# A change to a kernel

A Trainium2 kernel in raw Bass. Each change is traced through the code before it is run; then its result is given, and at the end why.

## The inputs

From the reference program:

~~~python
kernel_name = 'mk_seq_preln_d1_jaxref_r8_3473b1'
~~~

The reference program's inputs, by name, type and shape:

~~~text
L0_attn_tokens: float32 [16, 256, 128]
L0_attn_Wqg: float32 [128, 1280]
L0_attn_Wkv: float32 [128, 1280]
L0_attn_Wout: float32 [1024, 128]
L0_ffn_gate_kernel: float32 [128, 16]
L0_ffn_gate_bias: float32 [16]
L0_ffn_w_gate: float32 [16, 128, 64]
L0_ffn_w_up: float32 [16, 128, 64]
L0_ffn_w_down: float32 [16, 64, 128]
L0_ffn_sw_gate: float32 [128, 128]
L0_ffn_sw_up: float32 [128, 128]
L0_ffn_sw_down: float32 [128, 128]
~~~

## The kernel

This version passes the check below. Parts that the changes do not touch are left out, as marked.

~~~python
import math
from contextlib import ExitStack
import concourse.bass as bass
from concourse import mybir
F32 = mybir.dt.float32
F32R = mybir.dt.float32r
I32 = mybir.dt.int32
ALU = mybir.AluOpType
ACT = mybir.ActivationFunctionType
AX = mybir.AxisListType
P = 128
EPS_LN = 1e-5
INV_EPS = 1e12
MIN_NORM2 = 1e-24
RSQRT_MAGIC = 1597463007.0
SCALE = 2.5
SENTINEL = -2.0e38
def kernel_body(nc, tokens, Wqg, Wkv, Wout, gate_kernel, gate_bias,
                               w_gate, w_up, w_down, sw_gate, sw_up, sw_down, out):
    B, N, D = tokens.shape
    E, _, M = w_gate.shape
    T = N // P
    DV = 64
    H = Wout.shape[0] // DV
    DK = Wqg.shape[1] // H - DV
    NP = H // 2
    EC = E // 2
    FC = EC + 1
    NG = 4
    EG = E // NG
    TOP_K = 4
    HK = H * DK
    HV = H * DV
    SLOTS = NP
    assert D == P and T == 2 and DK == 16 and 2 * M == P and 2 * DV == P and H == E == 16 and FC == 9
    SKIP = ("-", "skip", 0)
    FILL = [
        [("F", "lg", 0), ("D", "y2", 0), ("D", "y2", 1)],
        [("N", "ones", 0), ("F", "gu", 0), ("P", "g", 0), ("N", "nT", 0), ("F", "gu", 1)],
        [("F", "gu", 2), ("P", "g", 1), ("F", "gu", 3), ("F", "gu", 4)],
        [("P", "g", 2), ("F", "gu", 5), ("F", "cT", 0), ("F", "gu", 6), ("O", "rT", 0)],
        [("O", "rB", 0), ("O", "rB", 1), ("F", "gu", 7), ("O", "rB", 2), ("L", "xT", 0), ("O", "rB", 3), ("P", "g", 3),
         ("F", "gu", 8)],
        [("O", "y", 0), ("L", "qk", 0), ("O", "y", 1), ("F", "cB", 0)],
        [("L", "qk", 1), ("L", "v", 0), ("F", "cB", 1), ("L", "v", 1), SKIP],
        [("L", "v", 2), ("F", "cB", 2), ("L", "v", 3), ("F", "cB", 3), ("O", "x2T", 0), SKIP],
    ]
    ENDS = {
        B: [
            [("F", "lg", 0), ("N", "ones", 0), ("D", "y2", 0), ("N", "nT", 0), ("D", "y2", 1), ("F", "gu", 0), ("F", "gu", 1),
             ("F", "gu", 2), ("O", "rT", 0), ("F", "gu", 3), ("O", "rB", 0), ("O", "rB", 1), ("F", "gu", 4), ("O", "rB", 2),
             ("F", "gu", 5), ("O", "rB", 3), ("F", "gu", 6), ("O", "y", 0), ("O", "y", 1), ("F", "cT", 0), ("F", "gu", 7),
             ("F", "gu", 8), ("F", "cB", 0), ("O", "x2T", 0), ("F", "cB", 1), ("F", "cB", 2), ("F", "cB", 3), SKIP],
        ] + [[]] * (SLOTS - 1),
        B + 1: [
            [("F", "lg", 0), ("F", "gu", 0), ("D", "y2", 0), ("D", "y2", 1), ("F", "gu", 1), ("F", "gu", 2), ("F", "gu", 3),
             ("F", "cT", 0), ("F", "gu", 4), ("F", "cB", 0), ("F", "gu", 5), ("F", "cB", 1), ("F", "gu", 6), ("F", "cB", 2),
             ("F", "gu", 7), ("F", "cB", 3), ("F", "gu", 8), SKIP, SKIP, SKIP],
        ] + [[]] * (SLOTS - 1),
    }
    def fill(s):
        return ENDS.get(s, FILL)
    def order(s):
        return [job for slot in fill(s) for job in slot]
    assert all(len(plan) == SLOTS and sum(len(slot) for slot in plan) % 4 == 0 for plan in (FILL, *ENDS.values()))
    OFFSET = {"L": 2, "P": 1, "N": 1, "A": 0, "O": -1, "F": -2, "D": -3}
    JOBS = {"xT": 1, "qk": 2, "v": 4, "g": 4, "ones": 1, "nT": 1, "rT": 1, "rB": 4, "y": 2,
            "x2T": 1, "lg": 1, "gu": FC, "cT": 1, "cB": 4, "y2": 2}
    def stages(s):
        on = {k for k, d in OFFSET.items() if k != "N" and 0 <= s + d < B}
        return on | {"N"} if on & {"P", "O"} else on
    FIRST_STEP, LAST_STEP = -2, B + 2
    with ExitStack() as ctx:
        def sb(name, shape, dt=F32):
            return ctx.enter_context(nc.sbuf_tensor(name, shape, dt))
        def sem(name):
            return ctx.enter_context(nc.semaphore(name))
# ... lines 78 to 92 left out
        RAW = 2 * (HK + HV) + 2 * FC * P
# ... lines 94 to 98 left out
        x_in = [sb(f"x_in{q}", [P, T, D]) for q in range(2)]
        x_res = [sb(f"x_res{q}", [P, T, D]) for q in range(2)]
        xn = sb("xn", [P, T, D])
        xh, xl = ([sb(f"{name}{q}", [P, N], F32R) for q in range(2)] for name in ("xh", "xl"))
# ... lines 103 to 105 left out
        qk_rows = [nc.dram_tensor(f"qk_rows{q}", [2 * 2 * NP * 2 * DK, N], F32, kind="Internal").ap() for q in range(2)]
# ... lines 107 to 122 left out
        st1, mv1 = sb("st1", [P, T, 6]), sb("mv1", [P, T, 2])
        st2, mv2 = sb("st2", [P, T, 6]), sb("mv2", [P, T, 2])
        minus_half = sb("minus_half", [P, 1])
        var1, rstd1 = sb("var1", [P, T]), sb("rstd1", [P, T])
        var2, rstd2 = sb("var2", [P, T]), sb("rstd2", [P, T])
        NS = T * H
# ... lines 129 to 132 left out
        rk2, vs = sb("rk2", [P, T, H]), sb("vs", [P, T, H])
        rq2 = [sb(f"rq2_{q}", [P, T, H]) for q in range(2)]
        nn, th, pairs = sb("nn", [P, T * H]), sb("th", [P, T * E]), sb("pairs", [P, T * NG, 6])
        sc, gsum, gt = sb("sc", [P, T * E]), sb("gsum", [P, T * NG]), sb("gt", [P, T, NG, NG])
        rank = sb("rank", [P, T * NG])
        EB = E + 8
# ... lines 139 to 142 left out
        ps_s = [ctx.enter_context(nc.psum_tensor(f"ps_s{k}", [P, 512], F32)) for k in range(2)]
        ps_a = ctx.enter_context(nc.psum_tensor("ps_a", [P, 512], F32))
        ps_d = ctx.enter_context(nc.psum_tensor("ps_d", [P, 512], F32))
        ps_f = [ctx.enter_context(nc.psum_tensor(f"ps_f{k}", [P, 512], F32)) for k in range(4)]
        def scratch(at, shape):
            n = math.prod(shape)
            flat = ps_d[:, at:at + n]
            if len(shape) == 1:
                return flat
            names = "abc"[:len(shape)]
            return flat.rearrange(f"p ({' '.join(names)}) -> p {' '.join(names)}", **dict(zip(names[1:], shape[1:])))
        roots, n_too = scratch(0, [NS + T * H]), scratch(64, [T * H])
        rnv, rn2 = roots[:, 0:NS].rearrange("p (t h) -> p t h", t=T), roots[:, NS:]
        bound, scales = scratch(96, [T * H]), scratch(128, [T, H])
        rstd_seen = {1: scratch(160, [T]), 2: scratch(162, [T])}
        bias_too, sc_too = scratch(176, [E]), scratch(192, [T * E])
        gsum_too, den = scratch(224, [T * NG]), scratch(232, [T])
        eq, comb = scratch(240, [T, NG, NG]), scratch(272, [T, E])
        repl = scratch(304, [T, EB])
        bank = {}
        def place_banks(s):
            bank.clear()
            bank.update({job[1:]: ps_f[n % 4] for n, job in enumerate(order(s)) if job != SKIP})
        x_loaded, x_back = ([sem(f"{name}{q}") for q in range(2)] for name in ("x_loaded", "x_back"))
        w_loaded = [sem(f"w_loaded{k}") for k in range(4)]
        c_loaded = sem("c_loaded")
        out_stored = sem("out_stored")
        consts_pool, consts_dve = sem("consts_pool"), sem("consts_dve")
        w_hi, w_lo = sem("w_hi"), sem("w_lo")
        done = {k: sem(f"{k}_done") for k in JOBS}
        read = {k: sem(f"{k}_read") for k in JOBS}
        scores_done, values_done = sem("scores_done"), sem("values_done")
        relu_done, probs_done = sem("relu_done"), sem("probs_done")
        a2_done, aw_done = sem("a2_done"), sem("aw_done")
        ln1_ready, xh_ready, rstd1_ready, rstd2_ready = sem("ln1_ready"), sem("xh_ready"), sem("rstd1_ready"), sem("rstd2_ready")
        qk_squared = sem("qk_squared")
        qk_stored, qk_loaded = [sem(f"qk_stored{q}") for q in range(2)], [sem(f"qk_loaded{q}") for q in range(2)]
        sums_done, vs_ready, v_normed = sem("sums_done"), sem("vs_ready"), sem("v_normed")
        gate_ready = sem("gate_ready")
        n_ready, tanh_n, r_ready = sem("n_ready"), sem("tanh_n"), sem("r_ready")
        ln2_ready, x2h_ready = sem("ln2_ready"), sem("x2h_ready")
# ... lines 184 to 188 left out
        def run_flat(step):
            for s in range(FIRST_STEP, LAST_STEP + 1):
                place_banks(s)
                step(s, s % 2, stages(s), s)
        def wait(eng, semaphore, value):
            if not isinstance(value, int) or value > 0:
                eng.wait_ge(semaphore, value)
        def broadcast(ap, shape, at):
            return ap.unsqueeze(at).broadcast_to(shape)
        QK_LOADS = 12 * 16
        def squares_at(j):
            return sq[:, (j % 2) * 512:(j % 2 + 1) * 512]
        @block.sync
        def _(sp):
            def load_x(b, q):
                sp.dma_start(x_in[q][:], tokens[b].rearrange("(t p) d -> p t d", p=P)).then_inc(x_loaded[q], 16)
            load_x(0, 0)
            sp.dma_start(big[:, 0:HK + HV], Wqg).then_inc(w_loaded[0], 16)
# ... lines 207 to 220 left out
            def store_qk(b, q):
                wait(sp, qk_loaded[q], (b - q) * (QK_LOADS // 2))
                rows = qk_rows[q].rearrange("(l p) n -> p l n", p=P)
                sp.dma_start(rows, qk_parts[:].rearrange("p l a c n -> p (l a c) n").bitcast(F32))\
                  .then_inc(qk_stored[q], 16)
            def load_qk(q):
                rows = qk_rows[q].rearrange("(l a k e d) n -> l a e d k n", l=2, a=2, e=2, d=DK)
                both = qk_rows[q].rearrange("(l m e d) n -> l e d m n", l=2, e=2, d=DK)
                for e in range(2):
                    for slot in range(4):
# ... lines 231 to 235 left out
                        else:
                            sp.dma_start(dst[:, 0], rows[lq, 0, e]).then_inc(qk_loaded[q], 16)
                            sp.dma_start(dst[:, 1], rows[lk, 1, e]).then_inc(qk_loaded[q], 16)
            def step(s, q, on, at):
                if "D" in on:
                    sp.wait_ge(read["y2"], (s - 2) * 2)
                    sp.dma_start(out[s - 3].rearrange("(t p) d -> p t d", p=P), o_sb[:])\
                      .then_inc(out_stored, 16)
                if "A" in on:
                    wait(sp, read["y"], 2 * (s - 1))
                    sp.dma_start(x_res[q][:], tokens[s].rearrange("(t p) d -> p t d", p=P)).then_inc(x_back[q], 16)
                if "L" in on:
                    b = s + 2
                    if b + 2 < B:
                        sp.wait_ge(ln1_ready, b + 1)
                        load_x(b + 2, q)
                    sp.wait_ge(read["qk"], 2 * b + 2)
                    store_qk(b, q)
                    sp.wait_ge(qk_stored[q], (b - q) * 8 + 16)
                    wait(sp, scores_done, 16 * (b - 1))
                    load_qk(q)
            for s in range(FIRST_STEP, LAST_STEP + 1):
# ... lines 258 to 260 left out
        def _(pool):
            n = [0]
            def built(ins):
                n[0] += 1
                ins.then_inc(consts_pool, 1)
                pool.wait_ge(consts_pool, n[0])
# ... lines 267 to 279 left out
                                         pattern=[[-2, 2], [-32, 4], [-1, 2]], channel_multiplier=1))
                view = pick[:, H:3 * H].rearrange("p (c j) -> p c j", j=8)
                built(pool.affine_select(out=view, in_=view, compare_op=ALU.not_equal, fill=1.0, base=-8,
                                         pattern=[[-32, 4], [-1, 8]], channel_multiplier=1))
                built(pool.memset(head16[:], 1.0))
                built(pool.affine_select(out=head16[:], in_=head16[:], compare_op=ALU.is_ge, fill=0.0, base=8 * DK,
                                         pattern=[[-DK, 32]], channel_multiplier=1))
                built(pool.affine_select(out=head16[:], in_=head16[:], compare_op=ALU.is_ge, fill=0.0, base=DK - 1 - 8 * DK,
                                         pattern=[[DK, 32]], channel_multiplier=-1))
            def root(dst, src, ready):
                pool.tensor_tensor(dst[:], src[:], minus_half[:].broadcast_to([P, T]), ALU.pow).then_inc(ready, 1)
            def step(s, q, on, at):
                for k in range(SLOTS):
                    if "A" in on:
                        for h in (2 * k, 2 * k + 1):
                            wait(pool, values_done, 8 * s + (h - 4) // 2 + 1)
                            pool.wait_ge(relu_done, 16 * s + h + 1)
                            pool.tensor_tensor(p[h % 4][:], r[h % 2][:], r[h % 2][:], ALU.mult).then_inc(probs_done, 1)
                    if k == 1 and "L" in on:
                        pool.wait_ge(ch_l, 3 * (s + 3))
                        root(rstd1, var1, rstd1_ready)
                    if k == 1 and at == FIRST_STEP:
                        tables()
                    if k == 6 and "O" in on:
                        pool.wait_ge(ch_n, 3 * s)
                        root(rstd2, var2, rstd2_ready)
                    if "P" in on:
                        b = s + 1
                        if k in (4, 5, 6, 7):
                            t, half = divmod(k - 4, 2)
                            pool.wait_ge(vs_ready, b + 1)
                            pool.wait_ge(read["v"], 4 * b + k - 3)
                            view = v[b % 3][:, t, half * 512:(half + 1) * 512].rearrange("p (h d) -> p h d", d=DV)
                            scale = vs[:, t, half * NP:(half + 1) * NP]
                            pool.tensor_tensor(view, view, broadcast(scale, [P, NP, DV], 2), ALU.mult)\
                                .then_inc(v_normed, 1)
            run_flat(step)
        @block.tensor
        def _(pe):
            pe.wait_ge(consts_pool, 3)
            weights = {"qk": 2, "v": 3, "g": 4, "gu": 6, "lg": 7, "y": 7, "y2": 7}
            def three(dst, stat, mov):
                pe.matmul(dst, stat[0], mov[0], start=True, stop=False)
                pe.matmul(dst, stat[0], mov[1], start=False, stop=False)
                return pe.matmul(dst, stat[1], mov[0], start=False, stop=True)
            def filler(stage, kind, j, s, q, on, at):
                b = s + OFFSET[stage]
                ps = bank[(kind, j)]
                pb = 1 - q
                xb = q if stage == "L" else pb
                if at < 3 and kind in weights:
                    pe.wait_ge(w_lo, weights[kind])
                tok = [slice(t * P, (t + 1) * P) for t in range(T)]
                if kind == "xT":
                    pe.wait_ge(ln1_ready, b + 1)
                    for t in range(T):
                        last = pe.transpose(ps[:, tok[t]], xn[:, t, :], ident[:])
                elif kind == "qk":
                    if j == 0:
                        pe.wait_ge(xh_ready, b + 1)
                        pe.wait_ge(read["xT"], b + 1)
                    for c in range(2):
                        cols = slice(j * HK + c * P, j * HK + (c + 1) * P)
                        last = three(ps[:, c * N:(c + 1) * N], (wqk[0][:, cols], wqk[1][:, cols]), (xh[xb][:], xl[xb][:]))
                elif kind == "v":
                    half = slice((j % 2) * 512, (j % 2 + 1) * 512)
                    last = three(ps[:, :], (xh[xb][:, tok[j // 2]], xl[xb][:, tok[j // 2]]), (wv[0][:, half], wv[1][:, half]))
                elif kind == "g":
                    for c in range(2):
                        cols = slice((2 * j + c) * P, (2 * j + c + 1) * P)
                        last = three(ps[:, c * N:(c + 1) * N], (wg[0][:, cols], wg[1][:, cols]), (xh[xb][:], xl[xb][:]))
                elif kind == "ones":
                    sums = []
                    if "O" in on:
                        pe.wait_ge(a2_done, 8 * (s - 1) + 8)
                        for a in range(2):
                            sums.append([(ones32[:, a, :], a2[:, 4 * a + c, :]) for c in range(4)])
                    if "P" in on:
                        pe.wait_ge(qk_squared, 2 * (s + 1) + 2)
                        sums.append([(head16[:], qk_sq[:, c // 2, c % 2, :]) for c in range(4)])
                    for i, tiles in enumerate(sums):
                        for c, (which, squared) in enumerate(tiles):
                            last = pe.matmul(ps[32 * c:32 * c + 32, 0:N], which, squared,
                                             start=(i == 0), stop=(i == len(sums) - 1))
                elif kind == "nT":
                    pe.wait_ge(read["ones"], b + 1)
                    for t in range(T):
                        last = pe.matmul(ps[:, t * 3 * H:(t + 1) * 3 * H], n2row[:, tok[t]], pick[:],
                                         start=True, stop=True)
                elif kind in ("rT", "cT"):
                    pe.wait_ge(r_ready if kind == "rT" else c_ready, b + 1)
                    src = rs if kind == "rT" else cs
                    for t in range(T):
# ... lines 373 to 398 left out
                else:
                    pe.wait_ge(read["cB"], 4 * b + 4)
                    for c in range(FC):
                        if c == EC:
                            pe.wait_ge(read["gu"], FC * b + FC)
                        last = pe.matmul(ps[:, 0:D], it[:, c, tok[j]], wdown[:, c, :],
                                         start=(c == 0), stop=(c == FC - 1))
                last.then_inc(done[kind], 1)
            def wait_for_bank(n, s, at):
                m, d = n - 4, 0
                while True:
# ... lines 410 to 417 left out
                    m -= 4
                wait(pe, read[kind], (s + d + OFFSET[stage]) * JOBS[kind] + j + 1)
            def scores(b, q, k):
                if k == 0:
                    pe.wait_ge(qk_loaded[q], (b - q) * (QK_LOADS // 2) + QK_LOADS)
                for t in range(T):
                    for e in range(2):
                        if t == 0:
                            wait(pe, relu_done, 16 * b + 2 * k + e - 1)
                        rows = slice(64 * e, 64 * e + 64)
                        last = pe.matmul(ps_s[e][:, t * N:(t + 1) * N],
                                         qkt[q][rows, 1, k, t * P:(t + 1) * P], qkt[q][rows, 0, k, :],
                                         start=True, stop=True)
                        if t == T - 1:
                            last.then_inc(scores_done, 1)
            def step(s, q, on, at):
                if at == FIRST_STEP + 1:
                    pe.wait_ge(consts_pool, 12)
                    pe.wait_ge(consts_dve, 3)
                n = 0
                for k in range(SLOTS):
# ... lines 439 to 448 left out
                    if "A" in on:
                        wait(pe, aw_done, 8 * s + k)
                        if k == 0:
                            pe.wait_ge(v_normed, 4 * s + 4)
# ... lines 453 to 463 left out
        def _(act):
# ... lines 465 to 470 left out
            def heads(w, c):
                return w.rearrange("p (h c) -> p h c", c=c)
            act.activation(heads(wqk[0][:, 0:HK], DK), gq[:, :, 0:DK], ACT.Copy).then_inc(w_hi, 1)
            act.wait_ge(w_loaded[3], 16)
            act.activation(heads(wqk[0][:, HK:2 * HK], DK), kv[:, :, 0:DK], ACT.Copy).then_inc(w_hi, 1)
            def value_weights():
                act.activation(heads(wv[0][:], DV), kv[:, :, DK:], ACT.Copy).then_inc(w_hi, 1)
                act.activation(heads(wg[0][:], DV), gq[:, :, DK:], ACT.Copy).then_inc(w_hi, 1)
                act.wait_ge(consts_dve, 3)
            def expert_weights():
                act.wait_ge(w_loaded[1], 32)
                act.activation(weg[0][:], big[:, base:base + FC * P], ACT.Copy).then_inc(w_hi, 1)
                act.wait_ge(w_loaded[2], 32)
                act.activation(weu[0][:], big[:, base + FC * P:base + 2 * FC * P], ACT.Copy).then_inc(w_hi, 1)
            def gates(j, s, q):
                b = s + 1
                dst = wt[1 - q][:, 2 * j:2 * j + 2, :]
                act.wait_ge(read["g"], 4 * b + j + 1)
                act.activation(dst, dst, ACT.Tanh).then_inc(gate_ready, 1)
            def evacuate(stage, kind, j, s, q):
                b = s + OFFSET[stage]
                pq = 1 - q
                ps = bank[(kind, j)]
                count = b * JOBS[kind] + j + 1
                if kind == "xT":
                    wait(act, done["g"], 4 * (b - 1))
                    act.wait_ge(done[kind], count)
                    act.activation(xh[q][:], ps[:, 0:N], ACT.Copy).then_inc(xh_ready, 1)
                elif kind == "qk":
                    wait(act, qk_stored[pq], (b - pq) * 8 + 8)
                    act.wait_ge(done[kind], count)
                    whole = ps[:].rearrange("p (c n) -> p c n", n=N)
                    act.activation(qk_parts[:, 0, j, :, :], whole, ACT.Copy)
                    wait(act, done["ones"], b)
                    act.activation(qk_sq[:, j, :, :], whole, ACT.Square).then_inc(qk_squared, 1)
                elif kind == "v":
                    if j == 0:
                        wait(act, values_done, 8 * (b - 2))
                    act.wait_ge(done[kind], count)
                    act.activation(v[b % 3][:, j // 2, (j % 2) * 512:(j % 2 + 1) * 512], ps[:], ACT.Copy)
                    wait(act, sums_done, 4 * b + j - 1)
                    act.activation(squares_at(j), ps[:], ACT.Square).then_inc(read[kind], 1)
                elif kind == "g":
                    if j == 0:
                        wait(act, aw_done, 8 * (b - 1))
                    act.wait_ge(done[kind], count)
                    dst = wt[pq][:, 2 * j:2 * j + 2, :]
                    act.activation(dst, ps[:].rearrange("p (c n) -> p c n", n=N), ACT.Silu).then_inc(read[kind], 1)
                elif kind == "ones":
                    act.wait_ge(done[kind], count)
                    act.activation(n2row[:], ps[:, 0:N], ACT.Copy).then_inc(read[kind], 1)
                elif kind in ("rT", "cT"):
                    spread, uses = (rt, "rB") if kind == "rT" else (ct, "cB")
                    wait(act, done[uses], 4 * b)
                    act.wait_ge(done[kind], count)
                    act.activation(spread[0:2 * H, :], ps[0:2 * H, 0:N], ACT.Copy).then_inc(read[kind], 1)
                elif kind == "x2T":
                    wait(act, done["gu"], FC * b)
                    act.wait_ge(done[kind], count)
                    act.activation(x2t, ps[:, 0:N], ACT.Copy)
                    act.activation(x2h[:], ps[:, 0:N], ACT.Copy).then_inc(x2h_ready, 1)
                elif kind == "lg":
                    act.wait_ge(done[kind], count)
                    act.activation(th[:], ps[:, 0:T * E], ACT.Tanh, scale=0.5).then_inc(read[kind], 1)
                elif kind == "gu":
                    if j == 0:
                        wait(act, done["y2"], 2 * b)
                    act.wait_ge(done[kind], count)
                    act.activation(it[:, j, :], ps[:, 0:N], ACT.Silu).then_inc(silu_done, 1)
            def step(s, q, on, at):
                for k in range(SLOTS):
                    if "A" in on:
                        for h in (2 * k, 2 * k + 1):
                            wait(act, probs_done, 16 * s + h - 1)
                            act.wait_ge(scores_done, 16 * s + h + 1)
                            act.activation(r[h % 2][:], ps_s[h % 2][:], ACT.Relu).then_inc(relu_done, 1)
                    if ("A" in on and k > 0) or ("O" in on and k == 0):
                        pair, b = (k - 1, s) if k > 0 else (NP - 1, s - 1)
                        if pair == 0:
                            wait(act, done["ones"], s + 2)
                            if at == 0:
                                act.wait_ge(w_lo, 4)
                        act.wait_ge(values_done, 8 * b + pair + 1)
                        act.activation(a2[:, pair, :], ps_a[:, 0:N], ACT.Square).then_inc(a2_done, 1)
                    if at == -1 and k == 4:
                        expert_weights()
                    for stage, kind, j in fill(at)[k]:
                        if stage in on:
                            evacuate(stage, kind, j, s, q)
                        if (kind, j) == ("qk", 1) and at == FIRST_STEP:
                            value_weights()
                        if (kind, j) == ("gu", 0 if at == B else 4) and "O" in on:
                            act.wait_ge(n_ready, s)
                            act.activation(nn[:], nn[:], ACT.Tanh).then_inc(tanh_n, 1)
                    for stage, kind, j in fill(at)[k - 1] if k > 0 else ():
                        if kind == "g" and stage in on:
                            gates(j, s, q)
            run_flat(step)
        @block.vector
        def _(dve):
            class Chain:
                def __init__(self, semaphore, per, b):
                    self.semaphore, self.per, self.b, self.n = semaphore, per, b, 0
                def __call__(self, ins, apart=False):
                    self.n += 1
                    assert self.n <= self.per
                    ins.then_inc(self.semaphore, 1)
                    dve.wait_ge(self.semaphore, self.b * self.per + self.n)
                    if apart:
                        dve.memset(carrier[:], 0.0)
                def end(self):
                    assert self.n == self.per, self.n
            def seed(link):
                m, y = ss[:], roots
                link(dve.tensor_single_scalar(y.bitcast(I32), m.bitcast(I32), 1, ALU.logical_shift_right))
                link(dve.tensor_scalar(y.bitcast(I32), y.bitcast(I32), -1.0, RSQRT_MAGIC, ALU.mult, ALU.add))
            def newton(link):
                m, y, t = ss[:], roots, half_m[:]
                link(dve.tensor_tensor(t, m, y, ALU.mult))
                link(dve.scalar_tensor_tensor(out=t, in0=t, scalar=-0.5, in1=y, op0=ALU.mult, op1=ALU.mult))
                link(dve.scalar_tensor_tensor(out=y, in0=t, scalar=1.5, in1=y, op0=ALU.add, op1=ALU.mult))
            NORM_OPS, P_OPS, O_OPS, F_OPS = 11, 2, 4, 17
            def row_stats(link, x, st, mv, var):
                for t in range(T):
                    last = dve.bn_stats(st[:, t, :], x[:, t, :])
                link(last, apart=True)
                for t in range(T):
                    last = dve.bn_aggr(mv[:, t, :], st[:, t, :])
                link(last)
                link(dve.tensor_scalar(var[:], mv[:, :, 1], EPS_LN, None, ALU.add))
            copies = [0]
            def normed_rows(which, x, mv, rstd, dst, ready):
                seen = rstd_seen[which]
                copies[0] += 1
                dve.tensor_copy(seen, rstd[:]).then_inc(rstd_copied, 1)
                dve.wait_ge(rstd_copied, copies[0])
                for t in range(T):
                    last = dve.scalar_tensor_tensor(out=dst[:, t, :], in0=x[:, t, :], scalar=mv[:, t, 0:1],
                                                    in1=seen[:, t:t + 1].broadcast_to([P, D]),
                                                    op0=ALU.subtract, op1=ALU.mult)
                last.then_inc(ready, 1)
            n = [0]
            def built(ins):
                n[0] += 1
                ins.then_inc(consts_dve, 1)
                dve.wait_ge(consts_dve, n[0])
# ... lines 617 to 630 left out
            base = raw_experts
            def rest(k, w, raw, c):
                dve.wait_ge(w_hi, k)
                lo, hi = w[1], w[0]
                if c:
                    lo, hi = lo.rearrange("p (h c) -> p h c", c=c), hi.rearrange("p (h c) -> p h c", c=c)
                dve.tensor_tensor(lo, raw, hi.bitcast(F32), ALU.subtract).then_inc(w_lo, 1)
            def query_key_weights():
                rest(1, [w[:, 0:HK] for w in wqk], gq[:, :, 0:DK], DK)
                rest(2, [w[:, HK:2 * HK] for w in wqk], kv[:, :, 0:DK], DK)
            def value_weights():
                rest(3, [w[:] for w in wv], kv[:, :, DK:], DV)
                rest(4, [w[:] for w in wg], gq[:, :, DK:], DV)
                dve.wait_ge(w_lo, 4)
                dve.wait_ge(consts_pool, 12)
                built(dve.tensor_copy(sel[:], selraw))
            def expert_weights():
                rest(5, [w[:] for w in weg], big[:, base:base + FC * P], 0)
                rest(6, [w[:] for w in weu], big[:, base + FC * P:base + 2 * FC * P], 0)
                dve.wait_ge(c_loaded, 80)
                dve.tensor_scalar(bias_too, bias[:], 0.5, None, ALU.add).then_inc(w_lo, 1)
            def low_parts(j, b):
                dve.wait_ge(qk_squared, 2 * b + j + 1)
                dve.tensor_tensor(qk_parts[:, 1, j, :, :], bank[("qk", j)][:].rearrange("p (c n) -> p c n", n=N),
                                  qk_parts[:, 0, j, :, :].bitcast(F32), ALU.subtract).then_inc(read["qk"], 1)
            def sums(j, b):
                t, half = divmod(j, 2)
                dve.wait_ge(read["v"], 4 * b + j + 1)
                dve.tensor_reduce(ssv[:, t, half * NP:(half + 1) * NP],
                                  squares_at(j).rearrange("p (h d) -> p h d", d=DV), AX.X, ALU.add)\
                   .then_inc(sums_done, 1)
            def head_sums(P_on, O_on, s):
                dve.wait_ge(done["nT"], s + 2)
                sums = bank[("nT", 0)][:, 0:T * 3 * H].rearrange("p (t h) -> p t h", t=T)
                if O_on:
                    last = dve.tensor_copy(n2.rearrange("p (t h) -> p t h", t=T), sums[:, :, 0:H])
                if P_on:
                    last = dve.tensor_scalar(ssqk[:], sums[:, :, H:3 * H], MIN_NORM2, None, ALU.max)
                last.then_inc(read["nT"], 1)
            def norms_start(link, P_on, O_on, s):
                if P_on:
                    dve.wait_ge(sums_done, 4 * s + 8)
                dve.wait_ge(read["nT"], s + 2)
                seed(link)
            def head_norms(link, b, c):
                c = c[:].rearrange("p t h -> p (t h)")
                link(dve.tensor_tensor(n_too, n2, rn2, ALU.mult))
                dve.tensor_tensor(nn[:], n_too, c, ALU.mult).then_inc(n_ready, 1)
                link(dve.scalar_tensor_tensor(out=bound, in0=c, scalar=INV_EPS, in1=rn2, op0=ALU.mult, op1=ALU.min))
                dve.wait_ge(n_ready, b + 1)
            def value_scales(link, b, c):
                link(dve.tensor_scalar(rnv, rnv, INV_EPS, None, ALU.min))
                dve.reciprocal(c[:], ssqk[:, :, 0:H])
                link(dve.reciprocal(rk2[:], ssqk[:, :, H:2 * H]))
                wait(dve, v_normed, 4 * b)
                dve.tensor_tensor(vs[:], rnv, rk2[:], ALU.mult).then_inc(vs_ready, 1)
            def head_scales(link, b):
                dve.wait_ge(tanh_n, b + 1)
                link(dve.tensor_tensor(scales, nn[:].rearrange("p (t h) -> p t h", t=T),
                                       bound.rearrange("p (t h) -> p t h", t=T), ALU.mult))
                split(link, rs, scales, r_ready)
            def split(link, dst, src, ready):
                hi = dst[:, :, 0, :]
                link(dve.tensor_copy(hi.bitcast(F32R), src))
                dve.tensor_tensor(dst[:, :, 1, :], src, hi, ALU.subtract).then_inc(ready, 1)
            def route_scores(link, b):
                dve.wait_ge(read["lg"], b + 1)
                for dst in (sc_too, sc[:]):
                    last = dve.scalar_tensor_tensor(out=dst.rearrange("p (t e) -> p t e", t=T),
                                                    in0=th[:].rearrange("p (t e) -> p t e", t=T), scalar=0.5,
                                                    in1=broadcast(bias_too, [P, T, E], 1), op0=ALU.mult, op1=ALU.add)
                link(last)
                too = sc_too.rearrange("p (g e) -> p g e", e=EG)
                s4 = sc[:].rearrange("p (g e) -> p g e", e=EG)
                dve.tensor_tensor(pairs[:, :, 0:3], s4[:, :, 0:3], too[:, :, 1:4], ALU.add)
                dve.tensor_tensor(pairs[:, :, 3:5], s4[:, :, 0:2], too[:, :, 2:4], ALU.add)
                link(dve.tensor_tensor(pairs[:, :, 5:6], s4[:, :, 0:1], too[:, :, 3:4], ALU.add))
                dve.tensor_reduce(gsum_too, pairs[:], AX.X, ALU.max)
                link(dve.tensor_reduce(gsum[:], pairs[:], AX.X, ALU.max))
# ... lines 710 to 724 left out
            def route_experts(link, b):
                dve.memset(carrier[:], 0.0)
                for t in range(T):
                    last = dve.max(top[:, t, :], cand[:, t, :])
                link(last)
                link(dve.memset(top[:, :, TOP_K:8], SENTINEL), apart=True)
                for t in range(T):
                    last = dve.match_replace(repl[:, t, :], top[:, t, :], cand[:, t, :], 0.0)
                link(last)
                link(dve.tensor_tensor(chosen[:], cand[:, :, 0:E], repl[:, :, 0:E], ALU.subtract))
                link(dve.tensor_reduce(den, chosen[:], AX.X, ALU.add))
                link(dve.tensor_scalar(den, den, 1e-20, None, ALU.add))
                link(dve.reciprocal(den, den))
                link(dve.scalar_tensor_tensor(out=comb, in0=chosen[:], scalar=SCALE,
                                              in1=broadcast(den, [P, T, E], 2), op0=ALU.mult, op1=ALU.mult))
                split(link, cs, comb, c_ready)
            def step(s, q, on, at):
                pq = 1 - q
                O, F = "O" in on, "F" in on
# ... lines 744 to 748 left out
                def gate_up(cs):
                    for c in cs:
                        dve.wait_ge(silu_done, FC * fb + c + 1)
                        dve.tensor_tensor(it[:, c, :], bank[("gu", c)][:, N:2 * N], it[:, c, :], ALU.mult)\
                           .then_inc(read["gu"], 1)
                def scale_heads(js):
                    for j in js:
                        dve.wait_ge(done["rB"], 4 * b + j + 1)
                        dve.wait_ge(aw_done, 8 * b + 8)
                        part = aw[pq][:, 2 * j:2 * j + 2, :]
                        dve.tensor_tensor(part, bank[("rB", j)][:].rearrange("p (c n) -> p c n", n=N), part, ALU.mult)\
                           .then_inc(read["rB"], 1)
                def scale_hidden(js):
                    for j in js:
                        dve.wait_ge(read["gu"], FC * fb + 2 * j + 2)
                        dve.wait_ge(done["cB"], 4 * fb + j + 1)
                        part = it[:, 2 * j:2 * j + 2, :]
                        dve.tensor_tensor(part, bank[("cB", j)][:].rearrange("p (c n) -> p c n", n=N), part,
                                          ALU.mult).then_inc(read["cB"], 1)
                def output_rows(ts=(0, 1)):
                    db = s - 3
                    wait(dve, out_stored, 16 * db)
                    for t in ts:
                        dve.wait_ge(done["y2"], 2 * db + t + 1)
                        dve.tensor_tensor(o_sb[:, t, :], bank[("y2", t)][:, 0:D], x1[pq][:, t, :], ALU.add)\
                           .then_inc(read["y2"], 1)
# ... lines 775 to 783 left out
                def gated_heads(k):
                    if ("A" in on and k > 0) or (O and k == 0):
                        pair, ab, ap = (k - 1, s, q) if k > 0 else (NP - 1, b, pq)
                        dve.wait_ge(a2_done, 8 * ab + pair + 1)
                        dve.wait_ge(gate_ready, 4 * ab + pair // 2 + 1)
                        if pair == 0:
                            wait(dve, done["y"], 2 * (s - 1))
                        dve.tensor_tensor(aw[ap][:, pair, :], ps_a[:, 0:N], wt[ap][:, pair, :], ALU.mult)\
                           .then_inc(aw_done, 1)
                def head_norm_roots():
                    norms_start(link_norms, P_on, O, s)
                    newton(link_norms)
                    if at < B:
                        gated_heads(2)
                    newton(link_norms)
                    newton(link_norms)
                def residual_row(t):
                    dve.wait_ge(done["y"], 2 * b + t + 1)
                    dve.tensor_tensor(x1[pq][:, t, :], bank[("y", t)][:, 0:D], x_res[pq][:, t, :], ALU.add)\
                       .then_inc(read["y"], 1)
                def second_norm():
                    wait(dve, done["lg"], b)
                    dve.wait_ge(rstd2_ready, b + 1)
                    normed_rows(2, x1[pq], mv2, rstd2, xn2, ln2_ready)
                def low_rows():
                    dve.wait_ge(x2h_ready, b + 1)
                    dve.tensor_tensor(x2l[:], bank[("x2T", 0)][:, 0:N], x2h[:].bitcast(F32), ALU.subtract)\
                       .then_inc(read["x2T"], 1)
                def last_heads():
                    gated_heads(0)
                    route_scores(link_f, fb)
                    head_sums(False, True, s)
                    head_norm_roots()
                    head_norms(link_o, b, rq2[pq])
                    output_rows([0])
                    head_scales(link_o, b)
                    link_o.end()
                    output_rows([1])
                    gate_up([0, 1, 2])
                    route_groups(link_f)
                    scale_heads([0])
                    gate_up([3])
                    scale_heads([1])
                    gate_up([4])
                    scale_heads([2])
                    gate_up([5])
                    scale_heads([3])
                    gate_up([6])
                    route_experts(link_f, fb)
                    link_f.end()
                    dve.wait_ge(x_back[pq], (b - pq) * 8 + 16)
                    residual_row(0)
                    residual_row(1)
                    dve.wait_ge(read["y"], 2 * b + 2)
                    row_stats(link_n, x1[pq], st2, mv2, var2)
                    link_n.end()
                    gate_up([7, 8])
                    second_norm()
                    scale_hidden([0])
                    low_rows()
                    scale_hidden([1, 2, 3])
                def last_experts():
                    route_scores(link_f, fb)
                    route_groups(link_f)
                    route_experts(link_f, fb)
                    link_f.end()
                    output_rows()
                    gate_up([0, 1, 2, 3, 4])
                    scale_hidden([0])
                    gate_up([5])
                    scale_hidden([1])
                    gate_up([6])
                    scale_hidden([2])
                    gate_up([7])
                    scale_hidden([3])
                    gate_up([8])
                if at == B:
                    return last_heads()
                if at == B + 1:
                    return last_experts()
                for k in range(SLOTS):
                    if k == 0:
                        gated_heads(k)
                        if F:
                            route_scores(link_f, fb)
                        if L_on:
                            dve.wait_ge(x_loaded[q], (s + 2 - q) * 8 + 16)
                            row_stats(link_l, x_in[q], st1, mv1, var1)
                            link_l.end()
                        if F:
                            route_groups(link_f)
                        if "D" in on:
                            output_rows()
                    if k == 1:
                        if F:
                            route_experts(link_f, fb)
                            link_f.end()
                        gated_heads(k)
                        if F:
                            gate_up([0])
                        if P_on or O:
                            head_sums(P_on, O, s)
                        if F:
                            gate_up([1])
                    if k == 2:
                        if P_on or O:
                            head_norm_roots()
                        if O:
                            head_norms(link_o, b, rq2[pq])
                        if F:
                            gate_up([2])
                        if F:
                            gate_up([3, 4])
                    if k == 3:
                        if O:
                            head_scales(link_o, b)
                            link_o.end()
                        gated_heads(k)
                        if F:
                            gate_up([5])
                        if P_on:
                            value_scales(link_p, s + 1, rq2[pq])
                            link_p.end()
                        if L_on:
                            wait(dve, done["xT"], s + 2)
                            dve.wait_ge(rstd1_ready, s + 3)
                            normed_rows(1, x_in[q], mv1, rstd1, xn, ln1_ready)
                        if at == FIRST_STEP:
                            query_key_weights()
                        if F:
                            gate_up([6])
                    if k == 4:
                        if O:
                            scale_heads([0, 1])
                        gated_heads(k)
                        if F:
                            gate_up([7])
                        if O:
                            scale_heads([2])
                        if L_on:
                            dve.wait_ge(xh_ready, s + 3)
                            dve.tensor_tensor(xl[q][:], bank[("xT", 0)][:, 0:N], xh[q][:].bitcast(F32), ALU.subtract)\
                               .then_inc(read["xT"], 1)
                        if O:
                            scale_heads([3])
                        if F:
                            gate_up([8])
                    if k == 5:
                        gated_heads(k)
                        if at == -1:
                            expert_weights()
                            dve.wait_ge(w_lo, 7)
                        if O:
                            dve.wait_ge(x_back[pq], (b - pq) * 8 + 16)
                            residual_row(0)
                        if L_on:
                            low_parts(0, s + 2)
                        if O:
                            residual_row(1)
                            dve.wait_ge(read["y"], 2 * b + 2)
                            row_stats(link_n, x1[pq], st2, mv2, var2)
                            link_n.end()
                        if F:
                            scale_hidden([0])
                    if k == 6:
                        gated_heads(k)
                        if L_on:
                            low_parts(1, s + 2)
                        if at == FIRST_STEP:
                            value_weights()
                        if L_on:
                            sums(0, s + 2)
                        if F:
                            scale_hidden([1])
                        if O:
                            second_norm()
                        if L_on:
                            sums(1, s + 2)
                    if k == 7:
                        gated_heads(k)
                        if L_on:
                            sums(2, s + 2)
                        if F:
                            scale_hidden([2])
                        if L_on:
                            sums(3, s + 2)
                        if F:
                            scale_hidden([3])
# ... lines 972 to 974 left out
_INS = ["L0_attn_tokens", "L0_attn_Wqg", "L0_attn_Wkv", "L0_attn_Wout", "L0_ffn_gate_kernel", "L0_ffn_gate_bias",
        "L0_ffn_w_gate", "L0_ffn_w_up", "L0_ffn_w_down", "L0_ffn_sw_gate", "L0_ffn_sw_up", "L0_ffn_sw_down"]
def kernel(**inputs):
# ... lines 978 to 982 left out
    for name in _INS:
        a = np.ascontiguousarray(inputs[name])
        arrays[f"in_{name}"] = a
        args.append(nc.dram_tensor(f"in_{name}", a.shape, mybir.dt.from_np(a.dtype), kind="ExternalInput").ap())
    shape = inputs["L0_attn_tokens"].shape
    args.append(nc.dram_tensor("out_0", shape, F32, kind="ExternalOutput").ap())
# ... lines 989 to 992 left out
~~~

## The check

Each version is built for the chip and then run in the instruction-level simulator with its race detector on. The run must end, and the outputs must be finite and agree with the reference within bounds. A version can fail by a data race, a semaphore race, a deadlock, NaN or inf, wrong values, a read of memory that it has not written, or a refusal by the build. The simulator fills memory that was never written with NaN and refuses most reads of bytes that still belong to an earlier tile.

## Change 1, to the kernel above

~~~diff
--- before.py
+++ after.py
@@ -46,6 +46,12 @@
         [("L", "v", 2), ("F", "cB", 2), ("L", "v", 3), ("F", "cB", 3), ("O", "x2T", 0), SKIP],
     ]
     ENDS = {
+        -1: [
+            [("L", "xT", 0), ("N", "ones", 0), ("P", "g", 0), ("N", "nT", 0), ("L", "qk", 0), ("P", "g", 1), ("L", "qk", 1),
+             ("P", "g", 2), ("P", "g", 3), SKIP, SKIP, SKIP],
+        ] + [[]] * (SLOTS - 1),
+        0: [FIRST + rest for FIRST, rest in zip(
+            ([("P", "v", 0), ("P", "v", 1)], [("P", "v", 2), ("P", "v", 3)]), FILL[:2])] + FILL[2:],
         B: [
             [("F", "lg", 0), ("N", "ones", 0), ("D", "y2", 0), ("N", "nT", 0), ("D", "y2", 1), ("F", "gu", 0), ("F", "gu", 1),
              ("F", "gu", 2), ("O", "rT", 0), ("F", "gu", 3), ("O", "rB", 0), ("O", "rB", 1), ("F", "gu", 4), ("O", "rB", 2),
@@ -162,7 +168,8 @@
         bank = {}
         def place_banks(s):
             bank.clear()
-            bank.update({job[1:]: ps_f[n % 4] for n, job in enumerate(order(s)) if job != SKIP})
+            for n, job in enumerate(order(s)):
+                bank[job] = bank[job[1:]] = ps_f[n % 4]
         x_loaded, x_back = ([sem(f"{name}{q}") for q in range(2)] for name in ("x_loaded", "x_back"))
         w_loaded = [sem(f"w_loaded{k}") for k in range(4)]
         c_loaded = sem("c_loaded")
@@ -295,7 +302,7 @@
                             wait(pool, values_done, 8 * s + (h - 4) // 2 + 1)
                             pool.wait_ge(relu_done, 16 * s + h + 1)
                             pool.tensor_tensor(p[h % 4][:], r[h % 2][:], r[h % 2][:], ALU.mult).then_inc(probs_done, 1)
-                    if k == 1 and "L" in on:
+                    if k == (0 if at == -1 else 1) and "L" in on:
                         pool.wait_ge(ch_l, 3 * (s + 3))
                         root(rstd1, var1, rstd1_ready)
                     if k == 1 and at == FIRST_STEP:
@@ -324,7 +331,7 @@
                 return pe.matmul(dst, stat[1], mov[0], start=False, stop=True)
             def filler(stage, kind, j, s, q, on, at):
                 b = s + OFFSET[stage]
-                ps = bank[(kind, j)]
+                ps = bank[(stage, kind, j)]
                 pb = 1 - q
                 xb = q if stage == "L" else pb
                 if at < 3 and kind in weights:
@@ -490,7 +497,7 @@
             def evacuate(stage, kind, j, s, q):
                 b = s + OFFSET[stage]
                 pq = 1 - q
-                ps = bank[(kind, j)]
+                ps = bank[(stage, kind, j)]
                 count = b * JOBS[kind] + j + 1
                 if kind == "xT":
                     wait(act, done["g"], 4 * (b - 1))
@@ -552,7 +559,7 @@
                                 act.wait_ge(w_lo, 4)
                         act.wait_ge(values_done, 8 * b + pair + 1)
                         act.activation(a2[:, pair, :], ps_a[:, 0:N], ACT.Square).then_inc(a2_done, 1)
-                    if at == -1 and k == 4:
+                    if at == 0 and k == 4:
                         expert_weights()
                     for stage, kind, j in fill(at)[k]:
                         if stage in on:
@@ -857,6 +864,26 @@
                     gate_up([7])
                     scale_hidden([3])
                     gate_up([8])
+                def low_x():
+                    dve.wait_ge(xh_ready, s + 3)
+                    dve.tensor_tensor(xl[q][:], bank[("xT", 0)][:, 0:N], xh[q][:].bitcast(F32), ALU.subtract)\
+                       .then_inc(read["xT"], 1)
+                def second_rows():
+                    row_stats(link_l, x_in[q], st1, mv1, var1)
+                    link_l.end()
+                    dve.wait_ge(rstd1_ready, s + 3)
+                    normed_rows(1, x_in[q], mv1, rstd1, xn, ln1_ready)
+                    head_sums(True, False, s)
+                    low_x()
+                    head_norm_roots()
+                    value_scales(link_p, s + 1, rq2[pq])
+                    link_p.end()
+                    low_parts(0, s + 2)
+                    low_parts(1, s + 2)
+                if at == -1:
+                    dve.wait_ge(x_loaded[q], (s + 2 - q) * 8 + 16)
+                    wait(dve, done["xT"], s + 2)
+                    return second_rows()
                 if at == B:
                     return last_heads()
                 if at == B + 1:
@@ -864,6 +891,9 @@
                 for k in range(SLOTS):
                     if k == 0:
                         gated_heads(k)
+                        if at == 0:
+                            sums(0, 1)
+                            sums(1, 1)
                         if F:
                             route_scores(link_f, fb)
                         if L_on:
@@ -878,6 +908,9 @@
                         if F:
                             route_experts(link_f, fb)
                             link_f.end()
+                        if at == 0:
+                            sums(2, 1)
+                            sums(3, 1)
                         gated_heads(k)
                         if F:
                             gate_up([0])
@@ -921,16 +954,14 @@
                         if O:
                             scale_heads([2])
                         if L_on:
-                            dve.wait_ge(xh_ready, s + 3)
-                            dve.tensor_tensor(xl[q][:], bank[("xT", 0)][:, 0:N], xh[q][:].bitcast(F32), ALU.subtract)\
-                               .then_inc(read["xT"], 1)
+                            low_x()
                         if O:
                             scale_heads([3])
                         if F:
                             gate_up([8])
                     if k == 5:
                         gated_heads(k)
-                        if at == -1:
+                        if at == 0:
                             expert_weights()
                             dve.wait_ge(w_lo, 7)
                         if O:
~~~

### Trace

1. Hunks in order.
- `ENDS[-1]`: nine jobs and three SKIP in slot 0, no `v` job. `ENDS[0]`: four `("P","v",j)` jobs ahead of FILL slots 0 and 1. Touches `ps_f[0..3]`.
- `place_banks`: adds a key with the stage.
- Pool: `root(rstd1…)` moves to k=0 at step -1; `ch_l`, `rstd1_ready`.
- PE `filler`, ACT `evacuate`: bank taken by `(stage, kind, j)`.
- ACT `expert_weights`: step -1 to step 0, k=4; `big`, `w_hi`.
- DVE: `low_x`, `second_rows` for step -1.
- DVE: `sums(0..3, 1)` in step 0; `sq`, `ssv`, `sums_done`.
- DVE `expert_weights`: step 0, k=5; `w_lo`, `bias_too`.

2. Plan sizes. FILL holds 3+5+4+5+8+4+5+6 = 40 jobs, step 0 holds 44, step -1 holds 12. All divide by 4 and each plan has 8 slots, so the assert holds. In step 0 the FILL jobs from slot 1 on shift by 4 and keep their banks. The key `("v", j)` is overwritten by the L jobs, but VectorE's `sums` reads `squares_at(j)`, not a bank, and PE and ACT now use the staged key.

3. Banks. In step -2 the last users are bank 0 `v3` (n=36), bank 1 `qk1` (n=29), bank 2 `v2` (n=34), bank 3 none. Step -1 (q=1, stages L, P, N): xT 0, ones 1, g0 2, nT 3, qk0 0, g1 1, qk1 2, g2 3, g3 0. Step 0: Pv0 0, Pv1 1, Pv2 1 (n=5), Pv3 2, ones 3, g0 1, nT 2. The look-back of `wait_for_bank` is left out. Its printed count for Pv1 is (0+1)*4+1+1 = 6, which equals the value ACT's Square for b=1, j=1 brings `read["v"]` to.

4. Is there a cycle in step -1? VectorE runs `row_stats` (`ch_l` reaches 6), Pool roots at k=0 after `ch_l >= 3*(−1+3) = 6`, and `normed_rows` brings `ln1_ready` to 2. PE then runs xT. `ones` needs `qk_squared >= 2`, given in step -2. nT needs `read["ones"] >= 1`; ACT's order is xT, ones, g0, qk0, g1, qk1, g2, g3, so that arrives second. `head_sums` needs `done["nT"] >= 1`, then `low_x` gives `read["xT"] = 2`, which qk0 needs; nT precedes qk0 on PE. `norms_start` needs `sums_done >= 4`, met in step -2. g3 on bank 0 needs `read["qk"] >= 3` from `low_parts(0, 1)`, which waits on `qk_squared >= 3`, from ACT's fourth job. Each wait is met by work issued earlier.

5. Overwrites in step -1.
- `mv1` and `xn` were last read for b=0. `wait(dve, done["xT"], 1)` stands before `second_rows`, and that transpose waited for `ln1_ready >= 1`.
- `qk_parts`: ACT waits `qk_stored[0] >= (1−0)*8+8 = 16`, the whole store of b=0; VectorE follows through `qk_squared`.
- `qk_sq`: `wait(act, done["ones"], 1)` precedes the Square.
- Bank 0: `low_x` reads after `xh_ready >= 2`, so ScalarE has finished. The Trainium skill, "PSUM — Partial Sum Buffer", counts even two readers on one bank and quadrant as a collision, and this wait keeps them apart.
- `x_in[1]`: reloaded after `ln1_ready >= 2`.
- The gates run at k=1 from `fill(-1)[0]`, each after `read["g"]`, and bring `gate_ready` to 4.

6. The value jobs of b=1 in step 0 (q=0). `xb = pb = 1`, and `xh[1]`, `xl[1]` were written in step -1 for b=1, behind qk0's waits. Counts are `done["v"]` 5 to 8, destination `v[1]`. The Squares wait for `sums_done >= 3, 4, 5, 6`. `sq` half 0 was last read by `sums(2, 0)` (count 3), half 1 by count 4, then 5 and 6 by the new `sums(0,1)` and `sums(1,1)`. `norms_start` at s=0 needs 8, reached by `sums(3,1)`. The L jobs for b=2 go on with 9 to 12 and waits 7 to 10. Pool scales `v[1]` at k=4..7 after `vs_ready >= 2` and `read["v"] >= 5..8`. `ssv` is overwritten after step -1's newton links, each of which waited on its own semaphore. `xh[1]` is next written in step 1 behind `done["g"] >= 8`. The same page states that matmuls complete in program order, and g of b=1 follows these v jobs. The counts agree from step -2 into the middle steps, and steps B and B+1 are untouched.

7. Does ACT's slot 1 in step 0 block PE? Before evacuating slot 1, ACT waits `done["ones"] >= 2` and `values_done >= 1`. `ones` now stands behind Pv2 and Pv3. Pv2 needs `read["v"] >= 6`, given in ACT's slot 0, whose Square needs only `sums_done >= 4`. Pv3 on bank 2 (`lg` is off) needs `read["qk"] >= 4`, and `ones` on bank 3 needs `read["g"] >= 3`, both from step -1. So `ones` runs without ACT's slot 1. g0 and nT then need `read["v"] >= 7` and 8, which ACT gives after the `a2` Square of pair 0, itself fed by slot 0's values.

8. `gated_heads(1)` now follows `sums(2,1)` and `sums(3,1)`, and PE's values in slot 1 wait `aw_done >= 1`. This needs Pv2, Pv3 and `ones` to be issued before that wait. Whether all fillers of a slot precede it lies in left-out lines of PE's `step`. The printed lines already force slot 1's first filler ahead of it, since `aw_done` 1 needs `a2_done` 1, which needs `done["ones"] >= 2`. With the fillers ahead, the chain PE, ACT, VectorE, PE runs forward.

9. Expert weights one step later. `w_hi` 5 and 6 come at ACT k=4 of step 0, `w_lo` 5 to 7 at VectorE k=5. Their readers are `gu` and `lg` at step 2 and `y` at step 1, each behind `pe.wait_ge(w_lo, weights[kind])` for `at < 3`. `bias_too` in `ps_d` is followed by `dve.wait_ge(w_lo, 7)` and first read in step 2; no printed ACT or PE line touches `ps_d`. Does anything in step 0 write the raw expert columns of `big` before k=5? ACT's `act.wait_ge(w_lo, 4)` before the first `a2` write guards only the four attention weights, whose raw part is 2*(256+1024) = 2560 columns against 8*256 = 2048 for `a2`. The allocations of `a2`, `aw`, `p`, `r` and `it` are left out, so an overlap is neither shown nor excluded. `it` is first written in step 2, after `done["gu"]`, hence after `w_lo >= 6`.

10. Legality and space. No buffer is added. `low_x` has one PSUM input and one SBUF input, and the moved instructions keep their operands and engines.

11. Weighing. No printed line gives a fault. The riskiest new accesses are the PE writes of Pv0 to Pv3 into banks 0, 1, 1, 2 and the reuse of `sq`, closed by the `read` count in `wait_for_bank` and by `wait(act, sums_done, 4*b + j - 1)`. Two possible faults rest on unseen lines: a race on `big` from the later expert copy (step 9), then a deadlock in slot 1 (step 8). The version is expected to pass.

Verdict before the run: it passes the check (chance of passing: 70 in 100).

### Result

The version passed the check. It also gave the right result on a Trainium2 chip.

## Why change 1 passed

A near version failed with a data race:

~~~text
PsumBankConflict: PSUM bank conflict (core 0): PE WRITE(ps_f2) and the earlier DVE READ(ps_f2) both use PSUM bank 6, partitions 0-31, and nothing orders them: the earlier instruction is DVE instruction #62 and engine PE is only synchronized with DVE instructions through #61.
Prior Instruction I-9436 : DVE TensorTensor wait:S[qk_squared]>=4 out=[dt.float32r@qk_parts_set+1536:[[2048, 128], [1, 512]]] in=[dt.float32@ps_f2_set:[[512, 128], [1, 512]], dt.float32@qk_parts_set+512:[[2048, 128], [1, 512]]] op=AluOpType.subtract  update:S[qk_read]++1
[cut]
~~~

From that version to this one:

~~~diff
--- before.py
+++ after.py
@@ -169,5 +169,6 @@
         def place_banks(s):
             bank.clear()
-            bank.update({job[1:]: ps_f[n % 4] for n, job in enumerate(order(s)) if job != SKIP})
+            for n, job in enumerate(order(s)):
+                bank[job] = bank[job[1:]] = ps_f[n % 4]
         x_loaded, x_back = ([sem(f"{name}{q}") for q in range(2)] for name in ("x_loaded", "x_back"))
         w_loaded = [sem(f"w_loaded{k}") for k in range(4)]
@@ -331,5 +332,5 @@
             def filler(stage, kind, j, s, q, on, at):
                 b = s + OFFSET[stage]
-                ps = bank[(kind, j)]
+                ps = bank[(stage, kind, j)]
                 pb = 1 - q
                 xb = q if stage == "L" else pb
@@ -497,5 +498,5 @@
                 b = s + OFFSET[stage]
                 pq = 1 - q
-                ps = bank[(kind, j)]
+                ps = bank[(stage, kind, j)]
                 count = b * JOBS[kind] + j + 1
                 if kind == "xT":
~~~

Step 0 now holds each `v` job twice: `("P", "v", j)` for sequence 1 and `("L", "v", j)` for sequence 2. Positions in `order(0)` put the P jobs at n = 0, 1, 5, 6 (banks 0, 1, 1, 2) and the L jobs at n = 34, 36, 38, 40 (banks 2, 0, 2, 0).

The near version keys banks by `job[1:]` alone, so the later L entry wins and Pv0 writes `ps_f[2]`. By the line `m, d = n - 4, 0`, `wait_for_bank` goes by position, so it guards bank 0, last used by g3 of step -1. The last user of bank 2 is qk1 of step -1, read by `low_parts(1, 1)`. The message shows that read: `wait:S[qk_squared]>=4` is 2*1+1+1, its input is `ps_f2`. The PE write is not printed; by the plans, Pv0 is the first job to write `ps_f[2]` after that read. PE is ordered only with the VectorE instruction before it, likely `low_parts(0, 1)`, for which g3 waited.

The rule comes from the code: a job must write the bank that its position waited for. `bank[(stage, kind, j)]` in `filler` and `evacuate` keeps that true; the first write to bank 2 in step 0 is then Pv3, behind `read["qk"] >= 4`. The Trainium skill, "PSUM — Partial Sum Buffer", states that two engines on one bank and quadrant at once raise an error and read wrong data.

The trace in hindsight. The forecast was right. Steps 2 and 3 decided it: step 2 saw the key `("v", j)` overwritten and the staged key repairing it, step 3 placed Pv0 to Pv3 on banks 0, 1, 1, 2. Step 4 holds: `qk_squared >= 3` comes "from ACT's fourth job"; in the order xT, ones, g0, qk0 the nT job has no ACT work, so the count stands. Steps 3, 7, 8 and 9 rested on left-out lines: the look-back of `wait_for_bank`, PE's `step`, the allocation of `big`. The run settles both doubts: no deadlock in slot 1, no race reported on `big`.

To carry over. When a plan change puts the same kind of job twice in one step, check that the key that picks its PSUM bank still tells the two apart, and that the bank written is the one whose last reader the position-based wait covers.
